# Layer-four attention logits: both score terms taken from the Wh projection and the neighbour term spread by PE transposes instead of a separate broadcast weight product

A Trainium2 kernel in raw Bass, reviewed for correctness before it was run.

## The reference

~~~python
import numpy as np
import jax
import jax.numpy as jnp
def _softmax(x, axis=-1):
    return jax.nn.softmax(x, axis=axis)
def _gelu(x):
    return jax.nn.gelu(x, approximate=True)
def _silu(x):
    return jax.nn.silu(x)
def _sigmoid(x):
    return jax.nn.sigmoid(x)
def _layernorm(x, axis=-1, eps=1e-05):
    m = jnp.mean(x, axis=axis, keepdims=True)
    v = jnp.var(x, axis=axis, keepdims=True)
    return (x - m) / jnp.sqrt(v + eps)
def _scatter_add(tgt, idx, src, axis=0):
    return tgt.at[idx].add(src)
def _segment_sum(src, seg, n):
    return jax.ops.segment_sum(src, seg, n)
kernel_name = 'mk_adj_preln_d4_adj_r2_6d8cc0'
def setup_inputs(seed: int=0):
    np.random.seed(seed)
    _w = jnp.asarray
    def _rec_inputs():
        import jax
        import jax.numpy as jnp
        _gk = jax.random.key(seed)
        x = -0.0005207 + 1.001 * jax.random.normal(jax.random.fold_in(_gk, 1), (64, 128, 64), jnp.float32)
        _a = jax.random.bernoulli(jax.random.fold_in(_gk, 2), 0.125, (64, 128, 128))
        _a = jnp.logical_or(_a, jnp.eye(128, dtype=bool))
        _af = _a.astype(jnp.float32)
        _af = _af * jax.random.uniform(jax.random.fold_in(_gk, 3), (64, 128, 128), jnp.float32, 0.05, 1)
        adj = _af
        return (x, adj)
    x, adj = _rec_inputs()
    def _L0_gnn_setup():
        import jax, jax.numpy as jnp
        import numpy as np
        key = jax.random.key(seed)
        k1, k2 = jax.random.split(key)
        B, N, D = (8, 2048, 64)
        x = jax.random.normal(k1, (B, N, D), dtype=jnp.float32)
        A = jax.random.uniform(k2, (B, N, N), dtype=jnp.float32)
        return {'x': x, 'A': A}
    _L0_gnn_all = _L0_gnn_setup()
    _L0_gnn_in = {k: v for k, v in _L0_gnn_all.items() if k in ()}
    del _L0_gnn_all
    def _L1_gnn_setup():
        import jax, jax.numpy as jnp
        import numpy as np
        key = jax.random.key(seed)
        ks = jax.random.split(key, 6)
        B, N, F, H, O = (2, 256, 64, 192, 64)
        x = jax.random.normal(ks[0], (B, N, F), dtype=jnp.float32)
        adj = jax.random.normal(ks[1], (B, N, N), dtype=jnp.float32)
        W1 = jax.random.normal(ks[2], (2 * F, H), dtype=jnp.float32) * (1.0 / np.sqrt(2 * F))
        b1 = jax.random.normal(ks[3], (H,), dtype=jnp.float32) * 0.02
        W2 = jax.random.normal(ks[4], (H, O), dtype=jnp.float32) * (1.0 / np.sqrt(H))
        b2 = jax.random.normal(ks[5], (O,), dtype=jnp.float32) * 0.02
        return {'x': x, 'adj': adj, 'W1': W1, 'b1': b1, 'W2': W2, 'b2': b2}
    _L1_gnn_all = _L1_gnn_setup()
    _L1_gnn_in = {k: v for k, v in _L1_gnn_all.items() if k in ('W1', 'b1', 'W2', 'b2')}
    del _L1_gnn_all
    def _L2_gnn_setup():
        import jax, jax.numpy as jnp
        import numpy as np
        B, L, C, OUT = (32, 512, 64, 64)
        BN_EPS = 1e-05
        key = jax.random.key(seed)
        kH, kA, kW = jax.random.split(key, 3)
        H = jax.random.normal(kH, (B, L, C), dtype=jnp.float32)
        A = jax.random.uniform(kA, (B, L, L), dtype=jnp.float32)
        gamma = jnp.ones((C,), jnp.float32)
        beta = jnp.zeros((C,), jnp.float32)
        W = jax.random.normal(kW, (C, OUT), dtype=jnp.float32) * 0.05
        b = jnp.zeros((OUT,), jnp.float32)
        return {'H': H, 'A': A, 'gamma': gamma, 'beta': beta, 'W': W, 'b': b}
    _L2_gnn_all = _L2_gnn_setup()
    _L2_gnn_in = {k: v for k, v in _L2_gnn_all.items() if k in ('gamma', 'beta', 'W', 'b')}
    del _L2_gnn_all
    def _L3_gnn_setup():
        import jax, jax.numpy as jnp
        import numpy as np
        ALPHA = 0.2
        NEG_INF = -9000000000000000.0
        key = jax.random.key(seed)
        k1, k2, k3, k4 = jax.random.split(key, 4)
        B, N, F_in, F_out = (32, 512, 64, 64)
        h = jax.random.normal(k1, (B, N, F_in), dtype=jnp.float32)
        adj = (jax.random.uniform(k2, (B, N, N)) < 0.05).astype(jnp.float32)
        adj = jnp.maximum(adj, jnp.eye(N, dtype=jnp.float32)[None])
        W = jax.random.normal(k3, (F_in, F_out), dtype=jnp.float32) * 0.1
        a = jax.random.normal(k4, (2 * F_out, 1), dtype=jnp.float32) * 0.1
        return {'h': h, 'adj': adj, 'W': W, 'a': a}
    _L3_gnn_all = _L3_gnn_setup()
    _L3_gnn_in = {k: v for k, v in _L3_gnn_all.items() if k in ('W', 'a')}
    del _L3_gnn_all
    return {'x': x, 'adj': adj, 'L1_gnn_W1': _L1_gnn_in['W1'], 'L1_gnn_b1': _L1_gnn_in['b1'], 'L1_gnn_W2': _L1_gnn_in['W2'], 'L1_gnn_b2': _L1_gnn_in['b2'], 'L2_gnn_gamma': _L2_gnn_in['gamma'], 'L2_gnn_beta': _L2_gnn_in['beta'], 'L2_gnn_W': _L2_gnn_in['W'], 'L2_gnn_b': _L2_gnn_in['b'], 'L3_gnn_W': _L3_gnn_in['W'], 'L3_gnn_a': _L3_gnn_in['a']}
def reference(x, adj, L1_gnn_W1, L1_gnn_b1, L1_gnn_W2, L1_gnn_b2, L2_gnn_gamma, L2_gnn_beta, L2_gnn_W, L2_gnn_b, L3_gnn_W, L3_gnn_a):
    import jax
    import jax.numpy as jnp
    def _L0_gnn_ref(x, A):
        import jax, jax.numpy as jnp
        import numpy as np
        deg = jnp.clip(jnp.sum(A, axis=2, keepdims=True), 1.0, None)
        A_norm = A / deg
        messages = jnp.matmul(A_norm, x)
        return messages
    def _L1_gnn_ref(x, adj, W1, b1, W2, b2):
        import jax, jax.numpy as jnp
        import numpy as np
        F = x.shape[-1]
        mask = (adj > 0.0).astype(x.dtype)
        W1a, W1b = (W1[:F], W1[F:])
        xj_proj = x @ W1a
        diff = x[:, :, None, :] - x[:, None, :, :]
        h = jax.nn.relu(xj_proj[:, :, None, :] + diff @ W1b + b1)
        hm = jnp.einsum('bjkh,bjk->bjh', h, mask)
        deg = jnp.sum(mask, axis=-1)
        return hm @ W2 + deg[..., None] * b2
    def _L2_gnn_ref(H, A, gamma, beta, W, b):
        import jax, jax.numpy as jnp
        import numpy as np
        B, L, C, OUT = (32, 512, 64, 64)
        BN_EPS = 1e-05
        batch, l, c = H.shape
        Hf = H.reshape(batch * l, c)
        mean = Hf.mean(axis=0)
        var = jnp.mean((Hf - mean) ** 2, axis=0)
        Hn = ((Hf - mean) * jax.lax.rsqrt(var + BN_EPS) * gamma + beta).reshape(batch, l, c)
        d = A.sum(axis=2)
        A_norm = jnp.sqrt(d)[:, :, None] * A * jax.lax.rsqrt(d)[:, None, :]
        A_hat = jnp.eye(l, dtype=A.dtype) - A_norm
        X = Hn @ W + b
        out = jnp.einsum('bij,bjo->bio', A_hat, X)
        return jax.nn.leaky_relu(out, negative_slope=0.01)
    def _L3_gnn_ref(h, adj, W, a):
        import jax, jax.numpy as jnp
        import numpy as np
        ALPHA = 0.2
        NEG_INF = -9000000000000000.0
        F_out = W.shape[1]
        Wh = jnp.matmul(h, W)
        a1, a2 = (a[:F_out, 0], a[F_out:, 0])
        s1 = Wh @ a1
        s2 = Wh @ a2
        e = s1[:, :, None] + s2[:, None, :]
        e = jnp.where(e > 0, e, ALPHA * e)
        attn_logits = jnp.where(adj > 0, e, NEG_INF)
        attention = jax.nn.softmax(attn_logits, axis=-1)
        h_out = jnp.matmul(attention, Wh)
        return jax.nn.elu(h_out)
    h = jnp.maximum(_layernorm(x, axis=-1), 0.0)
    x = x + _L0_gnn_ref(h, adj)
    h = jnp.maximum(_layernorm(x, axis=-1), 0.0)
    x = x + _L1_gnn_ref(h, adj, L1_gnn_W1, L1_gnn_b1, L1_gnn_W2, L1_gnn_b2)
    h = jnp.maximum(_layernorm(x, axis=-1), 0.0)
    x = x + _L2_gnn_ref(h, adj, L2_gnn_gamma, L2_gnn_beta, L2_gnn_W, L2_gnn_b)
    h = jnp.maximum(_layernorm(x, axis=-1), 0.0)
    x = x + _L3_gnn_ref(h, adj, L3_gnn_W, L3_gnn_a)
    return x
_drawn_inputs = setup_inputs
def setup_inputs(seed=0):
    import zlib
    import numpy as np
    out = dict(_drawn_inputs(seed))
    spreads = {'L2_gnn_gamma': (1.0, 0.6), 'L2_gnn_beta': (0.0, 0.1), 'L2_gnn_b': (0.0, 0.1)}
    factors = {'L3_gnn_a': 34.724}
    for name, (base, spread) in spreads.items():
        noise = np.random.default_rng([zlib.crc32(name.encode()), seed]).standard_normal(out[name].shape)
        drawn = base * np.exp(spread * noise) if base else spread * noise
        out[name] = jnp.asarray(drawn.astype(out[name].dtype))
    for name, factor in factors.items():
        out[name] = (out[name] * factor).astype(out[name].dtype)
    return out
~~~

## The kernel before

This version passed the check below.

Parts that the change does not touch are left out, as marked.

~~~python
from contextlib import ExitStack
import concourse.bass as bass
from concourse import mybir
F32 = mybir.dt.float32
BF16 = mybir.dt.bfloat16
ALU = mybir.AluOpType
ACT = mybir.ActivationFunctionType
AX_X = mybir.AxisListType.X
B, N, D, H = 64, 128, 64, 192
GB = 4
NG = B // GB
U = 4
ROUNDS = NG // U
HALF = H // 2
HB = 4
QB = HALF // HB
OH = 32
NOH = HALF // OH
LAG = 3
LN_EPS = 1e-5
BN_EPS = 1e-5
BIG = 2.0 ** 100
NEG_INF = -9000000000000000.0
LEAK2, LEAK3 = 0.01, 0.2
def layers(nc, x_d, adj_d, w1_d, b1_d, w2_d, b2_d, gamma_d, beta_d, w3_d, b3_d, w4_d, a_d, out_d):
    with ExitStack() as ctx:
        def sb(name, shape, dt=F32):
            return ctx.enter_context(nc.sbuf_tensor(name, shape, dt))
        def sem(name):
            return ctx.enter_context(nc.semaphore(name))
        bank = [ctx.enter_context(nc.psum_tensor(f"bank{i}", [128, 512], F32)) for i in range(8)]
        ident = sb("ident", [N, N])
        negbig_ident = sb("negbig_ident", [N, N], BF16)
        ones_bf = sb("ones_bf", [N, N], BF16)
        ones_f = sb("ones_f", [N, N])
        w1a = sb("w1a", [D, H])
        w1b = sb("w1b", [D, H])
        w_t = sb("w_t", [D + 1, 2, 2, HALF])
        w_j = sb("w_j", [D + 1, 2, 2, HALF])
        w2 = sb("w2", [HALF, 2, D])
        b2_bc = sb("b2_bc", [N, D])
        gamma_c = sb("gamma_c", [2 * D, 1])
        beta_c = sb("beta_c", [2 * D, 1])
        w3 = sb("w3", [2 * D, D])
        b3_bc = sb("b3_bc", [N, D])
        w4 = sb("w4", [2 * D, D])
        w4_pair = sb("w4_pair", [2 * D, 2, D + 1])
        w4_t = sb("w4_t", [D, 2, D])
        a_c = sb("a_c", [D, 2])
        wa2_pair = sb("wa2_pair", [2 * D, 2, N])
        x_all = sb("x_all", [N, B + 1, D])
        h_t_tile = sb("h_t_tile", [N, B + 1, N])
        h_t_all = h_t_tile[0:D + 1]
        h2_all = h_t_tile[:].rearrange("p b n -> p (b n)")[:, 0:B * D].rearrange("p (b f) -> p b f", f=D)
        edge_t_all = sb("edge_t_all", [N, B, N], BF16)
        no_edge_t_all = sb("no_edge_t_all", [N, B, N], BF16)
        def each(name, shape, dt=F32):
            return [sb(f"{name}{u}", shape, dt) for u in range(U)]
        abuf = each("abuf", [N, GB, N])
        a_t = each("a_t", [N, GB, N])
        xc = each("xc", [N, GB, D])
        sq = each("sq", [N, GB, D])
        hn = each("hn", [N, GB, D + 1])
        tmp = each("tmp", [N, GB, D])
        stat = each("stat", [N, 13, GB])
        degrees = sb("degrees", [N, B])
        degree_roots = sb("degree_roots", [N, 2, B])
        rhs = [sb(f"rhs{i}", [N, HALF, N], BF16) for i in range(2)]
        lq = [sb(f"lq{i}", [N, NOH, N], BF16) for i in range(2)]
        f4 = [sb(f"f4_{i}", [N, HALF, 4], BF16) for i in range(2)]
        parts = [sb(f"parts{i}", [HALF, 3, 2, N], BF16) for i in range(2)]
        rest_t = sb("rest_t", [HALF, 2, N])
        rest_j = sb("rest_j", [N, HALF])
        h_t = sb("h_t", [D + 1, N])
        p_j = [sb(f"p_j{i}", [N, HALF]) for i in range(2)]
        g = [sb(f"g{i}", [N, HB, N], BF16) for i in range(8)]
        count_p = sb("count_p", [N, HALF])
        sum_q = sb("sum_q", [N, HALF])
        hm = sb("hm", [N, 2, HALF])
        hm_t = sb("hm_t", [HALF, 2, N])
        wait_carrier = sb("wait_carrier", [N, 1])
        act_wait_carrier = sb("act_wait_carrier", [N, 1])
        bn_part = sb("bn_part", [N, 2, D])
        bn_parts = sb("bn_parts", [N, 4, D])
        ones_col = sb("ones_col", [N, 1], BF16)
        bn_mean_bc = sb("bn_mean_bc", [N, D])
        bn_mean_c = sb("bn_mean_c", [2 * D, 1])
        bn_v = sb("bn_v", [2 * D, 8])
        ws3_pair = sb("ws3_pair", [2 * D, 2, D])
        shift_bc = sb("shift_bc", [D, N])
# ... lines 91 to 100 left out
        h2_h3 = late(GB * N * 3 + GB // 2 * N, D)
        probs_t, h3_t = logits, h2_t
        xl, yl, wh, outb = (late(GB * (N * 4 + D * i), D) for i in range(4))
        s_w1 = sem("edge_weights_loaded")
# ... lines 105 to 129 left out
        A = Points("p0", vector=("xc1", "v1", "h0_ready", "edges_ready", "a_used", "xc2", "v2", "h1_ready"),
                   scalar=("at_copied", "sq1", "root1", "sq2", "root2", "h1t_copied"),
                   tensor=("at_psum", "l0_psum", "h1t_psum"))
        A_steps = [sem(f"p0_vector_steps{u}") for u in range(U)]
# ... lines 134 to 144 left out
        s_pqj = sem("pq_j_psum")
        s_s1t = sem("first_parts_t")
        s_s1j = sem("first_parts_j")
        s_pj = sem("p_j_copied")
        s_rest_t = sem("rests_t_ready")
        s_rest_j = sem("rests_j_ready")
        s_p23 = sem("parts_ready")
        s_pt = sem("second_parts_t")
        s_pjj = sem("second_parts_j")
        s_f23 = sem("f_parts_ready")
        s_fed = [sem(f"z_operands_loaded{i}") for i in range(2)]
        s_hmt = sem("hm_t_psum")
        s_hmc = sem("hm_t_copied")
        s_y = sem("edge_out_psum")
        s_x2 = sem("x2_ready")
        s_edge0 = sem("edge_phase_prepared")
        s_count = sem("counts_times_p")
        s_sum_q = sem("parts_summed")
        s_bn = sem("bn_vector")
        s_deg = sem("degree_square_roots")
        s_bnp = sem("bn_psum")
        s_bna = sem("bn_scalar")
        L = Points("p2", vector=("a_used", "y_ready", "xc", "v", "h3_ready", "max_ready",
                                 "att_scaled", "out_ready"),
                   scalar=("h2_ready", "at_copied", "dt_copied", "sq", "root", "h3t_copied", "term1_copied", "wh_copied", "e_copied", "exp_done", "pt_copied",
                           "elu_exp"),
                   tensor=("at_psum", "dt_psum", "x_psum", "ay_psum", "h3t_psum", "wh_psum", "e_psum", "pt_psum",
                           "att_psum"))
        L_steps = [sem(f"p2_vector_steps{u}") for u in range(U)]
        s_sum = sem("norm_differences")
        s_sq = sem("norm_squares")
        s_root = sem("norm_roots")
        s_var = sem("norm_variances")
        s_vn = sem("norm_steps")
        s_out = [sem(f"out_stored{u}") for u in range(U)]
        s_out_free = [sem(f"out_tile_free{u}") for u in range(U)]
        s_a2 = [sem(f"adj_loaded_again{u}") for u in range(U)]
        block = ctx.enter_context(nc.Block())
        def own_steps(eng, s, start, per_round=0, rnd=0):
            done = [0]
            def step(ins):
                done[0] += 1
                ins.then_inc(s, 1)
                eng.wait_ge(s, start + per_round * rnd + done[0])
            step.done = done
            return step
        def position(n):
            a, o = n // 2, n % 2
            return HB * (a + 8 * o) if a < 8 else 2 * OH + HB * (a - 8 + 4 * o)
# ... lines 194 to 211 left out
        W_LOADS = 13
        V_LN = 7
# ... lines 214 to 217 left out
        def _(sp):
            x_v = x_d.rearrange("b j f -> j b f")
            nb = B // ROUNDS
            for c in range(ROUNDS):
                sp.dma_start(x_all[:, 1 + c * nb:1 + (c + 1) * nb, :], x_v[:, c * nb:(c + 1) * nb, :]).then_inc(s_x, 16)
                if c == 0:
                    for u in range(U):
                        sp.dma_start(abuf[u][:], adj_v[u]).then_inc(s_a[u], 16)
                    weights = [(b2_bc[:], b2_d.rearrange("(o f) -> o f", o=1).broadcast_to([N, D])),
                               (w2[:], w2_d.rearrange("(c h) o -> h c o", c=2)),
                               (b3_bc[:], b3_d.rearrange("(o f) -> o f", o=1).broadcast_to([N, D])),
                               (a_c[:, 0:1], a_d[0:D, :]), (a_c[:, 1:2], a_d[D:2 * D, :])]
                    for half in (slice(0, D), slice(D, 2 * D)):
# ... lines 231 to 332 left out
        def _(act):
# ... lines 334 to 342 left out
            def first_norm(u, t):
                act.wait_ge(A.sem("edges_ready", u), A.before("edges_ready", t))
                act.wait_ge(A.sem("at_psum", u), A.now("at_psum", t))
                sc.copy(flat(a_t[u][:]), bank[2 * u][:]).then_inc(A.sem("at_copied", u), 1)
                yield
                yield from norm(u, t, "1")
            def norm(u, t, k):
                act.wait_ge(A.sem("xc" + k, u), A.now("xc" + k, t))
                sc.square(sq[u][:], xc[u][:]).then_inc(A.sem("sq" + k, u), 1)
                yield
                act.wait_ge(A.sem("v" + k, u), A.now("v" + k, t))
                sc.sqrt(stat[u][:, 3, :], stat[u][:, 2, :]).then_inc(A.sem("root" + k, u), 1)
                yield
            def aggregate(u, t):
# ... lines 357 to 369 left out
            def copy_h_t(m, gb):
                act.wait_ge(s_pqj, m)
                sc.square(act_wait_carrier[:], ones_f[:, 0:1])
                sc.copy(h_t[:], h_t_all[:, gb, :]).then_inc(s_ht, 1)
            def first_parts_t(m, half, loaded):
                act.wait_ge(s_ptq, m + 1)
                if loaded is not None:
                    act.wait_ge(s_fed[half], loaded)
                sc.copy(parts[half][:, 0].rearrange("p a b -> p (a b)"), bank[6][0:HALF, 0:2 * N]).then_inc(s_s1t, 1)
            def first_parts_j(m, half, combined):
                act.wait_ge(s_pqj, m + 1)
                if combined is not None:
                    act.wait_ge(s_f23, m)
                sc.copy(f4[half][:, :, 1], bank[7][:, HALF:2 * HALF]).then_inc(s_s1j, 1)
                if combined is not None:
                    act.wait_ge(s_comb[half], combined)
                sc.copy(p_j[half][:], bank[7][:, 0:HALF]).then_inc(s_pj, 1)
            def copy_hm_t(done):
                act.wait_ge(s_hmt, done)
                sc.copy(hm_t[:].rearrange("p c j -> p (c j)"), bank[6][0:HALF, 2 * N:4 * N]).then_inc(s_hmc, 1)
            act.wait_ge(s_p0, 1)
            act.wait_ge(s_const, 1)
            for u in range(U):
                act.wait_ge(A.sem("h1t_copied", u), A.before("h1t_copied", ROUNDS))
            sc.copy(h_t[:], h_t_all[:, 0, :]).then_inc(s_ht, 1)
            for m in range(2):
                first_parts_t(m, m, None)
            first_parts_j(0, 0, None)
            with act.Fori(0, B // 2) as pair:
                for b in (pair * 2, pair * 2 + 1):
                    for n in range(2 * QB):
# ... lines 401 to 409 left out
                        if n % 2:
                            act.wait_ge(s_za, b * QB + n // 2 + 1)
                            sc.activation(g[n % 8][:].rearrange("p h j -> p (h j)"), bank[n % 4][:], ACT.Sign).then_inc(s_ga, 1)
            copy_hm_t(B + 1)
            sc.sqrt(norm_stat[:, 3, :], degrees[:]).then_inc(s_deg, 1)
            for c in range(4):
                act.wait_ge(s_sum, c + 1)
                sc.square(scratch[1][:, c * 1024:(c + 1) * 1024], scratch[0][:, c * 1024:(c + 1) * 1024]).then_inc(s_sq, 1)
            act.wait_ge(s_var, 1)
            sc.sqrt(norm_stat[:, 3, :], norm_stat[:, 2, :]).then_inc(s_root, 1)
            for c in range(4):
                act.wait_ge(s_sum, 4 + c + 1)
                sc.square(scratch[1][:, c * 1024:(c + 1) * 1024], scratch[0][:, c * 1024:(c + 1) * 1024]).then_inc(s_sq, 1)
            act.wait_ge(s_bn, 4)
            sc.activation(bn_v[:, 1:2], bn_v[:, 0:1], ACT.Sqrt).then_inc(s_bna, 1)
            def second_layer(u, t):
                act.wait_ge(L.sem("h3t_psum", u), L.before("h3t_psum", t))
                sc.copy(h2_h3[u], h2_all[:, bass.ds((t * U + u) * GB, GB), :]).then_inc(L.sem("h2_ready", u), 1)
                yield
                act.wait_ge(L.sem("at_psum", u), L.now("at_psum", t))
                sc.copy(flat(a_t[u][:]), bank[2 * u][:]).then_inc(L.sem("at_copied", u), 1)
                yield
                act.wait_ge(L.sem("dt_psum", u), L.now("dt_psum", t))
                sc.copy(flat(h2_t[u]), bank[2 * u + 1][:, 0:2 * N]).then_inc(L.sem("dt_copied", u), 1)
                yield
                yield
                yield
                act.wait_ge(L.sem("xc", u), L.now("xc", t))
                sc.square(sq[u][:], xc[u][:]).then_inc(L.sem("sq", u), 1)
                yield
                act.wait_ge(L.sem("v", u), L.now("v", t))
                sc.sqrt(stat[u][:, 3, :], stat[u][:, 2, :]).then_inc(L.sem("root", u), 1)
                yield
            def attention(u, t):
                act.wait_ge(L.sem("h3t_psum", u), L.now("h3t_psum", t))
                sc.copy(flat(h3_t[u]), bank[2 * u][:, 0:2 * N]).then_inc(L.sem("h3t_copied", u), 1)
                yield
                act.wait_ge(L.sem("wh_psum", u), L.now("wh_psum", t))
                products = bank[2 * u + 1][:, 0:GB * (D + 1)].rearrange("p (b f) -> p b f", b=GB)
                sc.copy(stat[u][:, 12, :], products[:, :, D]).then_inc(L.sem("term1_copied", u), 1)
                sc.copy(wh[u], products[:, :, 0:D]).then_inc(L.sem("wh_copied", u), 1)
                act.wait_ge(L.sem("term1_copied", u), L.now("term1_copied", t))
                act.wait_ge(L.sem("e_psum", u), L.now("e_psum", t))
                for i in range(GB):
                    last = sc.activation(pairs[u][:, i, :], bank[2 * u][:, N * i:N * (i + 1)], ACT.Identity,
                                         bias=stat[u][:, 12, i:i + 1])
                last.then_inc(L.sem("e_copied", u), 1)
                yield
                act.wait_ge(L.sem("max_ready", u), L.now("max_ready", t))
                for i in range(GB):
                    last = sc.activation(pairs[u][:, i, :], no_edge[u][:, i, :], ACT.Exp, bias=stat[u][:, 9, i:i + 1],
                                         accum_out=stat[u][:, 10, i:i + 1])
                last.then_inc(L.sem("exp_done", u), 1)
                yield
                act.wait_ge(L.sem("pt_psum", u), L.now("pt_psum", t))
                sc.copy(flat(probs_t[u]), bank[2 * u + 1][:]).then_inc(L.sem("pt_copied", u), 1)
                yield
                act.wait_ge(L.sem("att_scaled", u), L.now("att_scaled", t))
                sc.activation(yl[u], tmp[u][:], ACT.Exp).then_inc(L.sem("elu_exp", u), 1)
                yield
            in_turn(second_layer(0, 0), second_layer(1, 0))
            in_turn(second_layer(2, 0), second_layer(3, 0), attention(0, 0), attention(1, 0))
            with act.Fori(1, ROUNDS) as t:
                in_turn(second_layer(0, t), second_layer(1, t), attention(2, t - 1), attention(3, t - 1))
                in_turn(second_layer(2, t), second_layer(3, t), attention(0, t), attention(1, t))
            in_turn(attention(2, ROUNDS - 1), attention(3, ROUNDS - 1))
        @block.tensor
        def _(pe):
            te = nc.tensor
            A.start(pe, "at_psum")
            L.start(pe, "at_psum")
            def first_norm(u, t):
                pe.wait_ge(A.sem("h1t_copied", u), A.before("h1t_copied", t))
                pe.wait_ge(s_a[u], t * 16 + 16)
                for i in range(GB):
                    last = te.transpose(bank[2 * u][:, N * i:N * (i + 1)], abuf[u][:, i, :], ident[:])
                last.then_inc(A.sem("at_psum", u), 1)
                yield
                pe.wait_ge(A.sem("edges_ready", u), A.now("edges_ready", t))
                pe.wait_ge(A.sem("at_copied", u), A.now("at_copied", t))
                for i in range(GB):
                    te.matmul(bank[2 * u + 1][:, (D + 1) * i:(D + 1) * (i + 1)], a_t[u][:, i, :], hn[u][:, i, :],
                              start=True, stop=True)
                for i in range(GB):
                    last = te.matmul(bank[2 * u + 1][:, (D + 1) * GB + i:(D + 1) * GB + i + 1],
                                     edge_t_all[:, bass.ds((t * U + u) * GB + i, 1), :].rearrange("p o k -> p (o k)"),
                                     ones_col[:], start=True, stop=True)
                last.then_inc(A.sem("l0_psum", u), 1)
                yield
            def aggregate(u, t):
                for _ in range(2):
                    yield
                pe.wait_ge(A.sem("h1_ready", u), A.now("h1_ready", t))
                te.matmul(bank[2 * u][:, 511:512], ident[:], ident[:, 0:1], start=True, stop=True)
                for i in range(GB):
                    last = te.transpose(bank[2 * u][0:D, N * i:N * (i + 1)], hn[u][:, i, 0:D], ident[:])
                last.then_inc(A.sem("h1t_psum", u), 1)
                yield
# ... lines 508 to 517 left out
            for u in range(U):
                pe.wait_ge(A.sem("h1t_copied", u), A.before("h1t_copied", ROUNDS))
            te.transpose(bank[0][0:D, 0:D], w4[0:D, :], ident[0:D, 0:D]).then_inc(s_bnp, 1)
            pe.wait_ge(s_wprep, 1)
            te.matmul(bank[0][:, 64:66], w4_t[:].rearrange("p o f -> p (o f)"), a_c[:], start=True, stop=True).then_inc(s_bnp, 1)
            pe.wait_ge(s_wprep, 2)
            def project_t(m, half, gb):
# ... lines 525 to 530 left out
            def project_j(m, half):
                pe.wait_ge(s_ht, m + 1)
                te.matmul(bank[7][:, 0:2 * HALF], h_t[:], w_j[:, half].rearrange("p a b -> p (a b)"),
                          start=True, stop=True).then_inc(s_pqj, 1)
            def edge_out_t(done, rests):
                pe.wait_ge(s_comb[1], done)
# ... lines 537 to 552 left out
            with pe.Fori(0, B // 2) as pair:
                for b in (pair * 2, pair * 2 + 1):
# ... lines 555 to 574 left out
                    for n in range(2 * QB):
# ... lines 576 to 597 left out
                        if n % 2 and anew:
                            te.matmul(bank[n % 4][:].rearrange("p (h j) -> p h j", h=HB), negbig_ident[:],
                                      no_edge_t_all[:, bass.ds(b, 1), :].broadcast_to([N, HB, N]),
                                      start=False, stop=True, skip_group_check=True).then_inc(s_za, 1)
                        else:
                            last.then_inc(s_za if n % 2 else s_zd, 1)
# ... lines 604 to 612 left out
            sums = bn_part[:].rearrange("p o f -> p (o f)")
            te.matmul(bank[0][:, 0:D], ones_f[:], bn_part[:, 0, :], start=True, stop=True)
            te.matmul(bank[0][:, 64:65], sums, ones_f[:, 0:1], start=True, stop=True).then_inc(s_bnp, 1)
            pe.wait_ge(s_bn, 3)
            te.matmul(bank[0][:, 64:65], sums, ones_f[:, 0:1], start=True, stop=True).then_inc(s_bnp, 1)
            pe.wait_ge(s_bn, 5)
            te.matmul(bank[1][:, 0:D], shift_bc[:], w3[0:D, :], start=True, stop=True).then_inc(s_bnp, 1)
            pe.wait_ge(s_bn, 6)
            def second_layer(u, t):
                pe.wait_ge(L.sem("att_scaled", u), L.before("att_scaled", t))
                pe.wait_ge(s_a2[u], t * 16 + 16)
                for i in range(GB):
                    last = te.transpose(bank[2 * u][:, N * i:N * (i + 1)], abuf[u][:, i, :], ident[:])
                last.then_inc(L.sem("at_psum", u), 1)
                yield
                pe.wait_ge(L.sem("pt_copied", u), L.before("pt_copied", t))
                pe.wait_ge(L.sem("h2_ready", u), L.now("h2_ready", t))
                te.matmul(bank[2 * u + 1][:, 511:512], ident[:], ones_f[:, 0:1], start=True, stop=True)
                for i in range(GB // 2):
                    last = te.transpose(bank[2 * u + 1][:, N * i:N * (i + 1)], h2_h3[u][:, 2 * i:2 * i + 2, :].rearrange("p o f -> p (o f)"), ident[:])
                last.then_inc(L.sem("dt_psum", u), 1)
                yield
                pe.wait_ge(L.sem("at_copied", u), L.now("at_copied", t))
                pe.wait_ge(L.sem("dt_copied", u), L.now("dt_copied", t))
                for i in range(GB // 2):
                    last = te.matmul(bank[2 * u][:, 2 * D * i:2 * D * (i + 1)], h2_t[u][:, i, :],
                                     ws3_pair[:].rearrange("p o f -> p (o f)"), start=True, stop=True)
                last.then_inc(L.sem("x_psum", u), 1)
                yield
                pe.wait_ge(L.sem("at_copied", u), L.now("at_copied", t))
                pe.wait_ge(L.sem("y_ready", u), L.now("y_ready", t))
                for i in range(GB):
                    last = te.matmul(bank[2 * u + 1][:, D * i:D * (i + 1)], a_t[u][:, i, :], yl[u][:, i, :], start=True, stop=True)
                last.then_inc(L.sem("ay_psum", u), 1)
                yield
            def attention(u, t):
                pe.wait_ge(L.sem("h3_ready", u), L.now("h3_ready", t))
                te.matmul(bank[2 * u][:, 511:512], ident[:], ones_f[:, 0:1], start=True, stop=True)
                for i in range(GB // 2):
                    last = te.transpose(bank[2 * u][:, N * i:N * (i + 1)], h2_h3[u][:, 2 * i:2 * i + 2, :].rearrange("p o f -> p (o f)"), ident[:])
                last.then_inc(L.sem("h3t_psum", u), 1)
                yield
                pe.wait_ge(L.sem("h3t_copied", u), L.now("h3t_copied", t))
                for i in range(GB // 2):
                    last = te.matmul(bank[2 * u + 1][:, 2 * (D + 1) * i:2 * (D + 1) * (i + 1)], h3_t[u][:, i, :],
                                     w4_pair[:].rearrange("p o f -> p (o f)"), start=True, stop=True)
                last.then_inc(L.sem("wh_psum", u), 1)
                for k in range(2):
                    last = te.matmul(bank[2 * u][:].rearrange("p (i o k) -> p i o k", o=2, k=N)[:, :, k, :], wa2_pair[:, k, :],
                                     h3_t[u], start=True, stop=True)
                last.then_inc(L.sem("e_psum", u), 1)
                yield
                pe.wait_ge(L.sem("exp_done", u), L.now("exp_done", t))
                for i in range(GB):
                    last = te.transpose(bank[2 * u + 1][:, N * i:N * (i + 1)], pairs[u][:, i, :], ident[:])
                last.then_inc(L.sem("pt_psum", u), 1)
                yield
                pe.wait_ge(L.sem("pt_copied", u), L.now("pt_copied", t))
                for i in range(GB):
                    last = te.matmul(bank[2 * u][:, D * i:D * (i + 1)], probs_t[u][:, i, :], wh[u][:, i, :], start=True, stop=True)
                last.then_inc(L.sem("att_psum", u), 1)
                yield
            in_turn(second_layer(0, 0), second_layer(1, 0))
            in_turn(second_layer(2, 0), second_layer(3, 0), attention(0, 0), attention(1, 0))
            with pe.Fori(1, ROUNDS) as t:
                in_turn(second_layer(0, t), second_layer(1, t), attention(2, t - 1), attention(3, t - 1))
                in_turn(second_layer(2, t), second_layer(3, t), attention(0, t), attention(1, t))
            in_turn(attention(2, ROUNDS - 1), attention(3, ROUNDS - 1))
        @block.vector
        def _(dve):
            ve = nc.vector
            def bc(col, n=D, m=GB):
                return col.rearrange("p (b o) -> p b o", o=1).broadcast_to([N, m, n])
            def inverse_root(step, v, root, r, t, u, out):
                yield from step(ve.reciprocal(r, root))
                yield from step(ve.tensor_tensor(t, r, r, ALU.mult))
                yield from step(ve.scalar_tensor_tensor(out=u, in0=t, scalar=-0.5, in1=v, op0=ALU.mult, op1=ALU.mult))
                yield from step(ve.scalar_tensor_tensor(out=out, in0=u, scalar=1.5, in1=r, op0=ALU.add, op1=ALU.mult))
            def norm_relu(step, x, out, u, t, points, k, done):
                st = stat[u]
                ve.memset(st[:, 11, :], 0.0)
                yield from step(ve.tensor_reduce(st[:, 0, :], x, AX_X, ALU.add))
                yield from step(ve.tensor_scalar(st[:, 1, :], st[:, 0, :], 1.0 / D, None, ALU.mult))
                ve.tensor_tensor(xc[u][:], x, bc(st[:, 1, :]), ALU.subtract).then_inc(points.sem("xc" + k, u), 1)
                yield
                dve.wait_ge(points.sem("sq" + k, u), points.now("sq" + k, t))
                yield from step(ve.tensor_reduce(st[:, 0, :], sq[u][:], AX_X, ALU.add))
                ve.tensor_scalar(st[:, 2, :], st[:, 0, :], 1.0 / D, LN_EPS, ALU.mult, ALU.add).then_inc(points.sem("v" + k, u), 1)
                yield
                dve.wait_ge(points.sem("v" + k, u), points.now("v" + k, t))
                dve.wait_ge(points.sem("root" + k, u), points.now("root" + k, t))
                yield from inverse_root(step, st[:, 2, :], st[:, 3, :], st[:, 4, :], st[:, 5, :], st[:, 6, :], st[:, 7, :])
                ve.scalar_tensor_tensor(out=out, in0=xc[u][:], scalar=0.0, in1=bc(st[:, 7, :]),
# ... lines 706 to 754 left out
            def first_norm(u, t):
                step = piecewise(dve, A_steps[u], V_P0, t)
                st = stat[u]
                x = x_all[:, bass.ds((t * U + u) * GB + 1, GB), :]
                if u % 2 == 0:
# ... lines 760 to 763 left out
                yield
                dve.wait_ge(A.sem("at_copied", u), A.now("at_copied", t))
                ve.tensor_scalar(edge_t_all[:, bass.ds((t * U + u) * GB, GB), :], a_t[u][:], 0.0, None, ALU.is_gt)
                ve.tensor_scalar(no_edge_t_all[:, bass.ds((t * U + u) * GB, GB), :], a_t[u][:], 0.0, None, ALU.is_le)\
# ... lines 768 to 771 left out
            def aggregate(u, t):
                for _ in range(5):
                    yield
                step = piecewise(dve, A_steps[u], V_P0, t, V_LN)
                st = stat[u]
                x = x_all[:, bass.ds((t * U + u) * GB + 1, GB), :]
                dve.wait_ge(A.sem("l0_psum", u), A.now("l0_psum", t))
# ... lines 779 to 782 left out
                yield from step(ve.reciprocal(st[:, 6, :], st[:, 10, :]))
                yield from step(ve.tensor_tensor(tmp[u][:], sums[:, :, 0:D], bc(st[:, 6, :]), ALU.mult))
                yield from step(ve.tensor_tensor(x, x, tmp[u][:], ALU.add))
                yield from step(ve.tensor_copy(st[:, 10, :], bank[2 * u + 1][:, GB * (D + 1):GB * (D + 2)]))
                yield from norm_relu(step, x, hn[u][:, :, 0:D], u, t, A, "2", "h1_ready")
                yield from step(ve.tensor_tensor(tmp[u][:], b2_bc[:].rearrange("p (o f) -> p o f", o=1).broadcast_to([N, GB, D]),
                                                 bc(st[:, 10, :]), ALU.mult))
                ve.tensor_tensor(x, x, tmp[u][:], ALU.add).then_inc(A_steps[u], 1)
                step.done[0] += 1
                dve.wait_ge(A_steps[u], t * V_P0 + step.done[0])
                assert step.done[0] == V_P0, step.done
            in_turn(first_norm(0, 0), first_norm(1, 0))
            dve.wait_ge(s_w, 16 * W_LOADS)
            in_turn(first_norm(2, 0), first_norm(3, 0), aggregate(0, 0), aggregate(1, 0))
            with dve.Fori(1, ROUNDS) as t:
                in_turn(first_norm(0, t), first_norm(1, t), aggregate(2, t - 1), aggregate(3, t - 1))
                in_turn(first_norm(2, t), first_norm(3, t), aggregate(0, t), aggregate(1, t))
            in_turn(aggregate(2, ROUNDS - 1), aggregate(3, ROUNDS - 1))
            dve.wait_ge(A.sem("h1t_copied", 2), A.before("h1t_copied", ROUNDS))
            for i in (4, 5):
                step(ve.memset(bank[i][:], 0.0))
            ve.memset(stat[0][:, 11, :], 0.0).then_inc(s_p0, 1)
            dve.wait_ge(s_bnp, 1)
            ve.memset(w4_pair[:], 0.0)
            ve.memset(wa2_pair[:], 0.0)
            ve.memset(ws3_pair[:], 0.0)
            for k in range(2):
                last = ve.tensor_copy(w4_t[:, k, :], bank[0][0:D, 0:D])
            last.then_inc(s_wprep, 1)
            dve.wait_ge(s_bnp, 2)
            step(ve.tensor_copy(bn_v[:, 0:2], bank[0][:, 64:66]))
            for k, half in enumerate((slice(0, D), slice(D, 2 * D))):
                ve.tensor_copy(w4_pair[half, k, 0:D], w4[half])
                ve.tensor_copy(w4_pair[half, k, D:D + 1], bn_v[half, 0:1])
                last = ve.tensor_copy(wa2_pair[half, k, :], bn_v[half, 1:2].broadcast_to([D, N]))
            last.then_inc(s_wprep, 1)
            def rests_t(m, half):
                dve.wait_ge(s_s1t, m + 1)
                if not isinstance(m, int) or m:
                    dve.wait_ge(s_p23, m)
                ve.tensor_tensor(rest_t[:].rearrange("p a b -> p (a b)"), bank[6][0:HALF, 0:2 * N],
                                 parts[half][:, 0].rearrange("p a b -> p (a b)"), ALU.subtract).then_inc(s_rest_t, 1)
            def rests_j(m, half):
                dve.wait_ge(s_s1j, m + 1)
                dve.wait_ge(s_pj, m + 1)
                if not isinstance(m, int) or m:
                    dve.wait_ge(s_f23, m)
                ve.tensor_tensor(rest_j[:], bank[7][:, HALF:2 * HALF], f4[half][:, :, 1], ALU.subtract).then_inc(s_rest_j, 1)
            def sums_of(half):
                return bank[4 + half][:, 0:4 * HALF].rearrange("p (h c) -> p h c", c=4)
            def combine_counts(half, done):
                dve.wait_ge(s_r[half], done)
                ve.tensor_tensor(count_p[:], sums_of(half)[:, :, 0], p_j[half][:], ALU.mult).then_inc(s_count, 1)
            def combine_parts(half):
                ve.tensor_reduce(sum_q[:], sums_of(half)[:, :, 1:4], AX_X, ALU.add).then_inc(s_sum_q, 1)
            def combine(half, done, halves):
                dve.wait_ge(s_count, halves)
                dve.wait_ge(s_sum_q, halves)
                if half == 0:
# ... lines 842 to 851 left out
            with dve.Fori(0, B // 2) as pair:
                for b in (pair * 2, pair * 2 + 1):
                    for n in range(2 * QB):
# ... lines 855 to 867 left out
                        if not n % 2:
                            dve.wait_ge(s_zd, b * QB + n // 2 + 1)
                            ve.scalar_tensor_tensor(out=g[n % 8][:], in0=bank[n % 4][:].rearrange("p (h j) -> p h j", h=HB),
                                                    scalar=0.0, in1=edge_t_all[:, bass.ds(b, 1), :].broadcast_to([N, HB, N]),
                                                    op0=ALU.is_gt, op1=ALU.mult).then_inc(s_gd, 1)
            combine_counts(1, B + 1)
# ... lines 874 to 923 left out
            dve.wait_ge(s_bnp, 4)
            ve.tensor_scalar(bn_v[:, 0:1], bank[0][:, 64:65], 1.0 / (B * N), BN_EPS, ALU.mult, ALU.add).then_inc(s_bn, 1)
            dve.wait_ge(s_bna, 1)
            dve.wait_ge(s_bn, 4)
# ... lines 928 to 931 left out
            for k, half in enumerate((slice(0, D), slice(D, 2 * D))):
                ve.tensor_scalar(ws3_pair[half, k, :], w3[half], bn_v[half, 6:7], None, ALU.mult)
            ve.tensor_copy(shift_bc[:], bn_v[0:D, 0:1].broadcast_to([D, N])).then_inc(s_bn, 1)
            dve.wait_ge(s_bnp, 5)
            ve.tensor_tensor(cb3[:], bank[1][:, 0:D], b3_bc[:], ALU.add).then_inc(s_bn, 1)
# ... lines 937 to 964 left out
            def attention(u, t):
                step = piecewise(dve, L_steps[u], V_P2, t, V_L2)
                st = stat[u]
                x = x_all[:, bass.ds((t * U + u) * GB + 1, GB), :]
                dve.wait_ge(L.sem("e_copied", u), L.now("e_copied", t))
                yield from step(ve.scalar_tensor_tensor(out=logits[u], in0=pairs[u], scalar=LEAK3, in1=pairs[u],
                                                        op0=ALU.mult, op1=ALU.max))
                yield from step(ve.tensor_tensor(no_edge[u], logits[u], no_edge[u], ALU.add))
                ve.tensor_reduce(st[:, 9, :], no_edge[u], AX_X, ALU.max, negate=True).then_inc(L.sem("max_ready", u), 1)
                for _ in range(4):
                    yield
                dve.wait_ge(L.sem("exp_done", u), L.now("exp_done", t))
                yield from step(ve.reciprocal(st[:, 8, :], st[:, 10, :]))
                dve.wait_ge(L.sem("att_psum", u), L.now("att_psum", t))
# ... lines 979 to 993 left out
_INS = ['x', 'adj', 'L1_gnn_W1', 'L1_gnn_b1', 'L1_gnn_W2', 'L1_gnn_b2', 'L2_gnn_gamma', 'L2_gnn_beta',
        'L2_gnn_W', 'L2_gnn_b', 'L3_gnn_W', 'L3_gnn_a']
def kernel(**inputs):
# ... lines 997 to 1001 left out
    for name in _INS:
        a = np.ascontiguousarray(inputs[name])
        arrays[f"in_{name}"] = a
        args.append(nc.dram_tensor(f"in_{name}", a.shape, mybir.dt.from_np(a.dtype), kind="ExternalInput").ap())
    out = nc.dram_tensor("out", (B, N, D), F32, kind="ExternalOutput").ap()
# ... lines 1007 to 1010 left out
~~~

## The change

The change drops the `wa2_pair` weights and the two wide matmuls that built the neighbour term of the logits. `w4_pair` gains a second extra column, so one projection yields Wh, s1 and s2. ScalarE copies both terms into a small `terms` tile. TensorE then transposes the broadcast s2 column into `bank[2 * u]`, and s1 is still added as the activation bias.

~~~diff
--- before.py
+++ after.py
@@ -43,12 +43,11 @@
         beta_c = sb("beta_c", [2 * D, 1])
         w3 = sb("w3", [2 * D, D])
         b3_bc = sb("b3_bc", [N, D])
         w4 = sb("w4", [2 * D, D])
-        w4_pair = sb("w4_pair", [2 * D, 2, D + 1])
+        w4_pair = sb("w4_pair", [2 * D, 2, D + 2])
         w4_t = sb("w4_t", [D, 2, D])
         a_c = sb("a_c", [D, 2])
-        wa2_pair = sb("wa2_pair", [2 * D, 2, N])
         x_all = sb("x_all", [N, B + 1, D])
         h_t_tile = sb("h_t_tile", [N, B + 1, N])
         h_t_all = h_t_tile[0:D + 1]
         h2_all = h_t_tile[:].rearrange("p b n -> p (b n)")[:, 0:B * D].rearrange("p (b f) -> p b f", f=D)
@@ -61,9 +60,10 @@
         xc = each("xc", [N, GB, D])
         sq = each("sq", [N, GB, D])
         hn = each("hn", [N, GB, D + 1])
         tmp = each("tmp", [N, GB, D])
-        stat = each("stat", [N, 13, GB])
+        stat = each("stat", [N, 12, GB])
+        terms = each("terms", [N, GB, 2])
         degrees = sb("degrees", [N, B])
         degree_roots = sb("degree_roots", [N, 2, B])
         rhs = [sb(f"rhs{i}", [N, HALF, N], BF16) for i in range(2)]
         lq = [sb(f"lq{i}", [N, NOH, N], BF16) for i in range(2)]
@@ -165,9 +165,9 @@
         s_bnp = sem("bn_psum")
         s_bna = sem("bn_scalar")
         L = Points("p2", vector=("a_used", "y_ready", "xc", "v", "h3_ready", "max_ready",
                                  "att_scaled", "out_ready"),
-                   scalar=("h2_ready", "at_copied", "dt_copied", "sq", "root", "h3t_copied", "term1_copied", "wh_copied", "e_copied", "exp_done", "pt_copied",
+                   scalar=("h2_ready", "at_copied", "dt_copied", "sq", "root", "h3t_copied", "terms_copied", "wh_copied", "e_copied", "exp_done", "pt_copied",
                            "elu_exp"),
                    tensor=("at_psum", "dt_psum", "x_psum", "ay_psum", "h3t_psum", "wh_psum", "e_psum", "pt_psum",
                            "att_psum"))
         L_steps = [sem(f"p2_vector_steps{u}") for u in range(U)]
@@ -444,16 +444,16 @@
                 act.wait_ge(L.sem("h3t_psum", u), L.now("h3t_psum", t))
                 sc.copy(flat(h3_t[u]), bank[2 * u][:, 0:2 * N]).then_inc(L.sem("h3t_copied", u), 1)
                 yield
                 act.wait_ge(L.sem("wh_psum", u), L.now("wh_psum", t))
-                products = bank[2 * u + 1][:, 0:GB * (D + 1)].rearrange("p (b f) -> p b f", b=GB)
-                sc.copy(stat[u][:, 12, :], products[:, :, D]).then_inc(L.sem("term1_copied", u), 1)
+                products = bank[2 * u + 1][:, 0:GB * (D + 2)].rearrange("p (b f) -> p b f", b=GB)
+                sc.copy(terms[u][:], products[:, :, D:D + 2]).then_inc(L.sem("terms_copied", u), 1)
                 sc.copy(wh[u], products[:, :, 0:D]).then_inc(L.sem("wh_copied", u), 1)
-                act.wait_ge(L.sem("term1_copied", u), L.now("term1_copied", t))
+                act.wait_ge(L.sem("terms_copied", u), L.now("terms_copied", t))
                 act.wait_ge(L.sem("e_psum", u), L.now("e_psum", t))
                 for i in range(GB):
                     last = sc.activation(pairs[u][:, i, :], bank[2 * u][:, N * i:N * (i + 1)], ACT.Identity,
-                                         bias=stat[u][:, 12, i:i + 1])
+                                         bias=terms[u][:, i, 0:1])
                 last.then_inc(L.sem("e_copied", u), 1)
                 yield
                 act.wait_ge(L.sem("max_ready", u), L.now("max_ready", t))
                 for i in range(GB):
@@ -653,14 +653,15 @@
                 last.then_inc(L.sem("h3t_psum", u), 1)
                 yield
                 pe.wait_ge(L.sem("h3t_copied", u), L.now("h3t_copied", t))
                 for i in range(GB // 2):
-                    last = te.matmul(bank[2 * u + 1][:, 2 * (D + 1) * i:2 * (D + 1) * (i + 1)], h3_t[u][:, i, :],
+                    last = te.matmul(bank[2 * u + 1][:, 2 * (D + 2) * i:2 * (D + 2) * (i + 1)], h3_t[u][:, i, :],
                                      w4_pair[:].rearrange("p o f -> p (o f)"), start=True, stop=True)
                 last.then_inc(L.sem("wh_psum", u), 1)
-                for k in range(2):
-                    last = te.matmul(bank[2 * u][:].rearrange("p (i o k) -> p i o k", o=2, k=N)[:, :, k, :], wa2_pair[:, k, :],
-                                     h3_t[u], start=True, stop=True)
+                yield
+                pe.wait_ge(L.sem("terms_copied", u), L.now("terms_copied", t))
+                for i in range(GB):
+                    last = te.transpose(bank[2 * u][:, N * i:N * (i + 1)], terms[u][:, i, 1:2].broadcast_to([N, N]), ident[:])
                 last.then_inc(L.sem("e_psum", u), 1)
                 yield
                 pe.wait_ge(L.sem("exp_done", u), L.now("exp_done", t))
                 for i in range(GB):
@@ -803,19 +804,17 @@
                 step(ve.memset(bank[i][:], 0.0))
             ve.memset(stat[0][:, 11, :], 0.0).then_inc(s_p0, 1)
             dve.wait_ge(s_bnp, 1)
             ve.memset(w4_pair[:], 0.0)
-            ve.memset(wa2_pair[:], 0.0)
             ve.memset(ws3_pair[:], 0.0)
             for k in range(2):
                 last = ve.tensor_copy(w4_t[:, k, :], bank[0][0:D, 0:D])
             last.then_inc(s_wprep, 1)
             dve.wait_ge(s_bnp, 2)
             step(ve.tensor_copy(bn_v[:, 0:2], bank[0][:, 64:66]))
             for k, half in enumerate((slice(0, D), slice(D, 2 * D))):
                 ve.tensor_copy(w4_pair[half, k, 0:D], w4[half])
-                ve.tensor_copy(w4_pair[half, k, D:D + 1], bn_v[half, 0:1])
-                last = ve.tensor_copy(wa2_pair[half, k, :], bn_v[half, 1:2].broadcast_to([D, N]))
+                last = ve.tensor_copy(w4_pair[half, k, D:D + 2], bn_v[half, 0:2])
             last.then_inc(s_wprep, 1)
             def rests_t(m, half):
                 dve.wait_ge(s_s1t, m + 1)
                 if not isinstance(m, int) or m:
~~~

## The check

The check is the build for the chip, then a run in the instruction-level simulator with its race detector on. The run must end, and the outputs must be finite and agree with the reference within bounds. The ways it can end:

A. it passes
B. a data race: two accesses to the same memory (SBUF, PSUM or DRAM) that nothing orders, a PSUM bank conflict among them
C. a semaphore race: a wait that different increments can meet, or an increment or clear that is not ordered with a wait and can change what the wait sees
D. deadlock or hang: instructions wait on each other for ever, whether the build finds the cycle, the simulator stops, or the run times out
E. NaN or inf turns up in an output or on the way
F. wrong values: finite, but they differ from the reference by more than the check allows
G. a read of memory that was never written or still holds another tile's data, or an access out of bounds
H. the build refuses the kernel: no space, an operand or instruction that the hardware rules do not allow, or a check of the builder such as low-precision accumulation
I. the chip stops the program with an error

## The review, before the run

**Order of waits between TensorE and ScalarE (least trusted).** The new e stage on TensorE depends on ScalarE: `pe.wait_ge(L.sem("terms_copied", u), ...)`. A new `yield` stands before it, so TensorE's `attention` has five stages: h3t, wh, e, pt, att. ScalarE's `attention` was not split. One stage still waits `wh_psum`, copies `terms` and `wh`, and then waits `e_psum`. The body of `in_turn` is not shown. The padding yields, such as `for _ in range(5): yield`, only make sense if it advances each generator by one stage in argument order.

Take the first mixed call, `in_turn(second_layer(2, 0), second_layer(3, 0), attention(0, 0), attention(1, 0))`.

TensorE:
- Round 1: at(2), at(3), h3t(0), h3t(1).
- Round 2: dt(2), dt(3), wh(0), wh(1).
- Round 3: x(2), x(3), e(0), e(1). Here x(2) first waits `at_copied` and `dt_copied` of unit 2.

ScalarE:
- Round 1: h2_ready(2), h2_ready(3), h3t_copied(0), h3t_copied(1).
- Round 2: at_copied(2), at_copied(3), then unit 0's long stage: wait wh_psum(0), copy terms, copy wh, wait e_psum(0).
- Round 3: dt_copied(2), and so on.

Rounds 1 and 2 of TensorE can complete. dt(2) needs only h2_ready(2), and wh(1) needs only h3t_copied(1), both from ScalarE's round 1. TensorE then stops at x(2) with `dt_copied(2)` at 0 and 1 wanted. That increment is in ScalarE's round 3. ScalarE stands in round 2 at `act.wait_ge(L.sem("e_psum", u), ...)` for unit 0, also at 0 with 1 wanted. That increment sits behind x(2) on TensorE.

The cycle is x(2) → dt_copied(2) → ScalarE's e_psum(0) wait → e(0) → x(2). No other engine increments either semaphore. The Trainium skill's page "PSUM — Partial Sum Buffer" says ScalarE's queue is strict FIFO, and each stream executes its waits in order, so nothing can pass.

The version before was safe. wh and e were issued together in TensorE's round 2, so e_psum(0) did not depend on dt_copied(2). The cycle would vanish if `in_turn` served attention first, or if ScalarE yielded between the `wh` copy and the e_psum wait. Nothing shown does either.

**Counts.** `terms_copied` replaces `term1_copied` in `Points`, one increment per unit and trip, with `now` on both waiters. `e_psum` still gets one increment per trip. The totals match; the order is the trouble.

**`terms` buffer.** ScalarE writes it. TensorE reads it after `terms_copied`, and ScalarE reads it as bias after its own wait. The next trip's write comes after ScalarE's wait on this trip's e_psum, which covers TensorE's reads, and after its wait on `max_ready`, which VectorE raises after its wait on `e_copied` and which covers the bias reads. No race.

**PSUM.** The e transposes overwrite `bank[2 * u]` after `h3t_copied`, carried through the wh stage. The wh products take 2·2·66 = 264 of 512 columns in `bank[2 * u + 1]`. The pt transposes overwrite that bank only after exp_done, which follows both copies on ScalarE. Safe.

**Values.** `bank[0][:, 64:66]` holds W·a1 and W·a2, and `bn_v[half, 0:2]` goes into columns D and D+1. The memset clears the off-diagonal blocks. Transposing s2 broadcast along the free axis gives out[i, j] = s2[j], and the bias adds s1[i]. The algebra is right.

**Shapes.** `products[:, :, D:D + 2]` is [N, 4, 2], as is `terms`. `stat` with 12 rows still covers index 11, the highest shown. SBUF use falls. The zero-step transpose operand is fp32 with one partition step; it looks legal, though no other stationary operand shown is broadcast.

Chances: A 4%, B 1%, C 0.5%, D 91%, E 0.5%, F 1%, G 0.5%, H 1%, I 0.5%.
Forecast: D

## The result

The version deadlocked.

~~~text
DeadlockException: Deadlock detected!
simulate(): machine quiescent with 21 timeline(s) still parked — deadlock:
  core 0 I-1085: parked on SemWait { wait: SyncWait { sync_type: semaphore, id: 173, ant_name: Some("p2_tensor0"), wait_mode: sem_ge_imm, wait_value: Some(16), wait_reg: None }, receive_overhead_ns: 8 }
  core 0 I-1086: parked on DeviceAcquire { device: Engine { engine: Activation, component: WAIT_STAGE }, role: OTHER, parts: DeviceParts { mask: 65535, mode: 0 } }
  core 0 I-1087: parked on DeviceAcquire { device: Engine { engine: Activation, component: WAIT_STAGE }, role: OTHER, parts: DeviceParts { mask: 65535, mode: 0 } }
  core 0 I-1088: parked on DeviceAcquire { device: Engine { engine: Activation, component: WAIT_STAGE }, role: OTHER, parts: DeviceParts { mask: 65535, mode: 0 } }
  core 0 I-1090: parked on DeviceAcquire { device: Engine { engine: Activation, component: WAIT_STAGE }, role: OTHER, parts: DeviceParts { mask: 65535, mode: 0 } }
  core 0 I-1091: parked on DeviceAcquire { device: Engine { engine: Activation, component: WAIT_STAGE }, role: OTHER, parts: DeviceParts { mask: 65535, mode: 0 } }
  core 0 I-1093: parked on DeviceAcquire { device: Engine { engine: Activation, component: WAIT_STAGE }, role: OTHER, parts: DeviceParts { mask: 65535, mode: 0 } }
  core 0 I-2784: parked on DeviceAcquire { device: Engine { engine: PE, component: WAIT_STAGE }, role: OTHER, parts: DeviceParts { mask: 65535, mode: 0 } }
  core 0 I-2784: parked on SemWait { wait: SyncWait { sync_type: semaphore, id: 171, ant_name: Some("p2_scalar2"), wait_mode: sem_ge_imm, wait_value: Some(15), wait_reg: None }, receive_overhead_ns: 29 }
  core 0 I-2785: parked on DeviceAcquire { device: Engine { engine: PE, component: WAIT_STAGE }, role: OTHER, parts: DeviceParts { mask: 65535, mode: 0 } }
  core 0 I-2787: parked on DeviceAcquire { device: Engine { engine: PE, component: WAIT_STAGE }, role: OTHER, parts: DeviceParts { mask: 65535, mode: 0 } }
  core 0 I-4437: parked on SemWait { wait: SyncWait { sync_type: semaphore, id: 169, ant_name: Some("p2_scalar0"), wait_mode: sem_ge_imm, wait_value: Some(21), wait_reg: None }, receive_overhead_ns: 7 }
  core 0 I-4439: parked on DeviceAcquire { device: Engine { engine: DVE, component: WAIT_STAGE }, role: OTHER, parts: DeviceParts { mask: 65535, mode: 0 } }
  core 0 I-4442: parked on DeviceAcquire { device: Engine { engine: DVE, component: WAIT_STAGE }, role: OTHER, parts: DeviceParts { mask: 65535, mode: 0 } }
[cut]
~~~

## The repair

A later version passed the same check. Against the failing version:

~~~diff
--- before.py
+++ after.py
@@ -425,35 +425,35 @@
             def second_layer(u, t):
                 act.wait_ge(L.sem("h3t_psum", u), L.before("h3t_psum", t))
                 sc.copy(h2_h3[u], h2_all[:, bass.ds((t * U + u) * GB, GB), :]).then_inc(L.sem("h2_ready", u), 1)
                 yield
                 act.wait_ge(L.sem("at_psum", u), L.now("at_psum", t))
                 sc.copy(flat(a_t[u][:]), bank[2 * u][:]).then_inc(L.sem("at_copied", u), 1)
                 yield
                 act.wait_ge(L.sem("dt_psum", u), L.now("dt_psum", t))
                 sc.copy(flat(h2_t[u]), bank[2 * u + 1][:, 0:2 * N]).then_inc(L.sem("dt_copied", u), 1)
-                yield
-                yield
-                yield
+                for _ in range(4):
+                    yield
                 act.wait_ge(L.sem("xc", u), L.now("xc", t))
                 sc.square(sq[u][:], xc[u][:]).then_inc(L.sem("sq", u), 1)
                 yield
                 act.wait_ge(L.sem("v", u), L.now("v", t))
                 sc.sqrt(stat[u][:, 3, :], stat[u][:, 2, :]).then_inc(L.sem("root", u), 1)
                 yield
             def attention(u, t):
                 act.wait_ge(L.sem("h3t_psum", u), L.now("h3t_psum", t))
                 sc.copy(flat(h3_t[u]), bank[2 * u][:, 0:2 * N]).then_inc(L.sem("h3t_copied", u), 1)
                 yield
                 act.wait_ge(L.sem("wh_psum", u), L.now("wh_psum", t))
                 products = bank[2 * u + 1][:, 0:GB * (D + 2)].rearrange("p (b f) -> p b f", b=GB)
                 sc.copy(terms[u][:], products[:, :, D:D + 2]).then_inc(L.sem("terms_copied", u), 1)
                 sc.copy(wh[u], products[:, :, 0:D]).then_inc(L.sem("wh_copied", u), 1)
+                yield
                 act.wait_ge(L.sem("terms_copied", u), L.now("terms_copied", t))
                 act.wait_ge(L.sem("e_psum", u), L.now("e_psum", t))
                 for i in range(GB):
                     last = sc.activation(pairs[u][:, i, :], bank[2 * u][:, N * i:N * (i + 1)], ACT.Identity,
                                          bias=terms[u][:, i, 0:1])
                 last.then_inc(L.sem("e_copied", u), 1)
                 yield
                 act.wait_ge(L.sem("max_ready", u), L.now("max_ready", t))
                 for i in range(GB):
~~~

## Which parts matter

Each of these was run through the same check:

- only the part of the repair at lines 434 to 436 (from `yield`) of the failing version: deadlocked, as before
- only the part of the repair at lines 451 to 451 (from `act.wait_ge(L.sem("terms_copied", u), L.now("terms_copied", t))`) of the failing version: deadlocked, as before

## Why

The fault is the new stage on TensorE, which ScalarE's matching code did not follow. In TensorE's `attention` the change put `yield` and `pe.wait_ge(L.sem("terms_copied", u), L.now("terms_copied", t))` before the work that increments `e_psum`. ScalarE's `attention` still copied `terms` and `wh` and waited for `e_psum` in one stage.

Code order, with `in_turn` advancing each generator one stage in argument order, for `second_layer(2, …)` beside `attention(0, …)`:

- TensorE: stage 3 of `second_layer(2)` waits for `dt_copied` of unit 2 and issues the x matmuls. Stage 3 of `attention(0)`, with the e transposes, comes after it.
- ScalarE: stage 2 of `attention(0)` waits for `e_psum` of unit 0. Stage 3 of `second_layer(2)`, which increments `dt_copied`, comes after it.

TensorE therefore waits for an increment that lies behind ScalarE's wait, and ScalarE waits for one that lies behind TensorE's wait. In the version before, e was issued in the same stage as wh, ahead of x, so the cycle did not exist.

The tool's numbers fit. `Points` lists nine tensor points with `e_psum` seventh, and twelve scalar points with `dt_copied` third and `e_copied` ninth.

- ScalarE is parked on `p2_tensor0` at 16 = 9 + 7, which is `e_psum` of unit 0.
- TensorE is parked on `p2_scalar2` at 15 = 12 + 3, which is `dt_copied` of unit 2. It is not parked at 14, so `at_copied` had arrived.
- VectorE is parked on `p2_scalar0` at 21 = 12 + 9, which is `e_copied` of unit 0. It only waits behind ScalarE.

All three values are one full pass above the bare positions. That fits counters that start one pass up, with the first mixed call as the place, since that call already holds the cycle. The printed code does not prove this, so the trip stays open.

The `yield` inserted at line 451 removes this cycle. The `e_psum` wait moves to ScalarE's stage 3, after `dt_copied` of units 2 and 3.

Alone it is not enough: that run still deadlocked. It also moves every later stage of ScalarE's `attention` back by one. The `elu_exp` stage goes from 5 to 6. The `xc` wait of `second_layer` stands in stage 6, and `second_layer` comes first in each round. So ScalarE would wait for `xc` of unit 2 before it does `elu_exp` of unit 0, where the passing version did them the other way round. If VectorE needs `elu_exp` of unit 0 before it produces `xc` of unit 2, a second cycle closes.

The change from three yields to `for _ in range(4):` puts the `xc` wait in stage 7 and restores the old order. Alone it leaves the `e_psum` wait in stage 2, and that run deadlocked as well.

Both parts are therefore needed, and the full repair contains nothing else. It is a cure: it changes the issue order, removes no wait, and the repaired version passed. The spelling as a `for` loop does not matter; the fourth yield does.

The second cycle is an inference. VectorE's `second_layer` and the end of its `attention` lie in lines left out, and the message of the run with line 451 alone is not printed.

## On a chip

It would hang on a chip too, because the cycle lies in the engines' own instruction order and semaphore waits. The Trainium skill's page "Debugging Trainium Hangs" names an unsatisfiable set of semaphore waits as a cause of hangs. No chip run is shown.

## The review in hindsight

The review was right in letter and in cause. The deciding step was to write out the rounds of both engines for the first mixed call and compare the position of e(0) with that of dt_copied(2). It ended in "x(2) → dt_copied(2) → ScalarE's e_psum(0) wait → e(0) → x(2)". The two parked waits, 15 on `p2_scalar2` and 16 on `p2_tensor0`, are the same two.

One remark needs a limit. The review says that the cycle would vanish if "ScalarE yielded between the `wh` copy and the e_psum wait". That is right for this cycle, but it is not a full repair: the run of that part alone still deadlocked. The review did not carry the shift on to the later stages. Counting them would have shown that `elu_exp` lands in round 6, behind the `xc` wait of `second_layer`, reversing an order that the passing version had.

A small slip is "`dt_copied(2)` at 0 and 1 wanted". The tool shows one counter per engine and unit, shared by all points in the list. The conclusion does not depend on it.

## What to carry to other kernels

When a stage is split on one engine of an interleaved pipeline, write the rounds of every engine side by side. For each wait, check that nothing its producer needs first, directly or through program order, stands behind that wait on the waiting engine.
Adding a yield on the other engine removes the first cycle but also moves every later stage of that generator. Check the order of those stages against the other generators again; here either half of the repair alone still deadlocked.
Balanced increment counts do not show that the order is free of cycles.
